# A change to a kernel

A Trainium2 kernel in raw Bass. Each change is traced through the code before it is run; then its result is given, and at the end why.

## The inputs

From the reference program:

~~~python
kernel_name = 'mk_perceiver_d1_seqx_r2_0a805f'
~~~

The reference program's inputs, by name, type and shape:

~~~text
x: float32 [64, 32, 512]
ctx_768: float32 [64, 257, 384]
L0_xattn_w_q: float32 [512, 1024]
L0_xattn_w_k: float32 [384, 1024]
L0_xattn_w_v: float32 [384, 1024]
L0_xattn_w_o: float32 [1024, 512]
L0_xattn_b_o: float32 [512]
L0_attn_w_attn: float32 [512, 1536]
L0_attn_w_proj: float32 [512, 512]
L0_attn_decay_raw: float32 [16]
L0_ffn_w1: float32 [512, 2048]
L0_ffn_b1: float32 [2048]
L0_ffn_w2: float32 [2048, 512]
L0_ffn_b2: float32 [512]
~~~

## The kernel

This version passes the check below. Parts that the changes do not touch are left out, as marked.

~~~python
from contextlib import ExitStack
import concourse.bass as bass
from concourse import mybir
F32 = mybir.dt.float32
F32R = mybir.dt.float32r
F16 = mybir.dt.float16
BF16 = mybir.dt.bfloat16
ALU = mybir.AluOpType
ACT = mybir.ActivationFunctionType
AX = mybir.AxisListType.X
P = 128
BANK = 512
QUAD = 32
HI, LO = 0, 1
# ... lines 15 to 17 left out
B, T, C = 64, 32, 512
S, CC = 257, 384
# ... lines 20 to 22 left out
ROWS = B * T
INNER = HX * DX
DMA = 16
class Room:
# ... lines 27 to 32 left out
    def sb(self, name, shape, dt=F32, side=None):
        return self.stack.enter_context(self.nc.sbuf_tensor(f"{self.name}_{name}", shape, dt, side=side))
    def ring(self, name, n, shape, dt=F32):
        return [self.sb(f"{name}{i}", shape, dt) for i in range(n)]
    def banks(self, name, n):
        t = self.stack.enter_context(
            self.nc.psum_tensor(f"{self.name}_bank_{name}", [P, n, BANK], F32))
        return [t[:, i, :] for i in range(n)]
    def sems(self, *names):
        made = [self.nc.alloc_semaphore(name=f"{self.name}_{n}") for n in names]
        self.used += made
        return made
    def sem_ring(self, name, n):
        return self.sems(*[f"{name}{i}" for i in range(n)])
def f32(ap):
    return ap.bitcast(F32)
def three(a, b):
    return [(a(HI), b(HI)), (a(HI), b(LO)), (a(LO), b(HI))]
def accumulate(e, out, terms):
    last = len(terms) - 1
    for n, (lhsT, rhs) in enumerate(terms):
        made = e.matmul(out, lhsT, rhs, start=n == 0, stop=n == last)
# ... lines 55 to 61 left out
class Scaled:
    def __init__(self, room, ident, ident_ready, banks, moments, z=(), parts=None, side=None):
        self.ident, self.ident_ready, self.banks, self.moments = ident, ident_ready, banks, moments
# ... lines 65 to 69 left out
        self.steps, self.rooted, self.chain, self.turned, self.hi, self.lo = room.sems(
            "ln_steps", "ln_rooted", "ln_chain", "ln_turned", "ln_hi", "ln_lo")
    def part(self, j):
# ... lines 73 to 75 left out
    def guard(self, e, j=0):
        at = self.part(j)
        e.tensor_scalar(self.safe[:, at], self.moments[:, at, 1], EPS, None, ALU.add).then_inc(self.steps, 1)
    def finish(self, e, j=0):
        at, n = self.part(j), 7 * j
# ... lines 81 to 98 left out
    def scale(self, e, i, x):
        for j, (first, _) in enumerate(self.parts):
# ... lines 101 to 104 left out
        e.tensor_scalar(self.home(i), x, self.minus[:, i:i + 1], self.inv[:, i:i + 1],
                        ALU.add, ALU.mult).then_inc(self.chain, 1)
    def turn(self, e, i):
        bank, z = self.banks[i % len(self.banks)], self.home(i)
# ... lines 109 to 111 left out
        if i >= len(self.banks):
            e.wait_ge(self.lo, i - len(self.banks) + 1)
        for k in range(C // P):
            made = e.transpose(bank[:, k * P:(k + 1) * P], z[:, k * P:(k + 1) * P], self.ident[:])
        made.then_inc(self.turned, 1)
    def high(self, e, i, zt, row):
        bank = self.banks[i % len(self.banks)].rearrange("p (k r) -> p k r", k=C // P)
        e.wait_ge(self.turned, i + 1)
        e.activation(zt[:, HI, :, row:row + P], bank, ACT.Copy).then_inc(self.hi, 1)
    def low(self, e, i, zt, row):
        bank = self.banks[i % len(self.banks)].rearrange("p (k r) -> p k r", k=C // P)
        e.wait_ge(self.hi, i + 1)
        e.tensor_tensor(zt[:, LO, :, row:row + P], bank, f32(zt[:, HI, :, row:row + P]),
                        ALU.subtract).then_inc(self.lo, 1)
class FirstRows:
    def __init__(self, nc, stack, ident, ident_ready, moments):
        room = stack.enter_context(Room(nc, "p4a"))
# ... lines 129 to 137 left out
class FirstProducts:
    def __init__(self, nc, stack, ident, ident_ready, moments):
        room = stack.enter_context(Room(nc, "p5a"))
        self.early = 4
        self.w1 = room.sb("w1", [P, 2, C // P, C], F32R, side="right")
        self.zt = room.sb("zt", [P, 2, C // P, self.early * P], F32R, side="right")
        self.norm = Scaled(room, ident, ident_ready, [], moments, parts=[(0, self.early), (self.early, ROWS // P)],
                           side="right")
        self.w_in, self.w_hi, self.w_lo = room.sems("w_in", "w_hi", "w_lo")
def cross_attention(nc, stack, ident, ident_ready, x_rows, w_q, w_k, w_v, w_o, b_o, ctx_dram, q_dram, o_dram,
                    x1_dram, moments, w_attn, w_proj):
    G = 512
    NR, NQ, KT, NM = G // P, ROWS // G, C // P, INNER // P
    GB = 8
    GR = GB * T
# ... lines 153 to 158 stand in the diff
    KEYS = SP * P
    SCALE = DX ** -0.5
    KO, NX = INNER // P, GR // P
    EARLY = 6
    with Room(nc, "p2") as room:
        def carve(within, name, shape, dt=F32):
            return within.enter_context(nc.sbuf_tensor(f"p2_{name}", shape, dt))
        with ExitStack() as first:
            wq = carve(first, "wq", [P, 2, KT, INNER], F32R)
            zts = [carve(first, f"zt{i}", [P, 2, KT, G], F32R) for i in range(2)]
            xs = [carve(first, f"x{i}", [P, C])[:] for i in range(4)]
            raw = [carve(first, f"raw{i}", [P, INNER])[:] for i in range(3)]
            wkr = carve(first, "wk_raw", [P, KC, INNER])
        with ExitStack() as second:
            qo = carve(second, "qo", [P, 2, KC, GB, HX, T], F32R)
        wattn = carve(stack, "wattn", [P, 2, KT, 3 * C], F32R)
        wproj = carve(stack, "wproj", [P, 2, KT, C], F32R)
        ahead = FirstRows(nc, stack, ident, ident_ready, moments)
        third = room.stack
        x1s = [carve(third, f"x1_{i}", [P, C]) for i in range(3)]
        carve(third, "gap", [P, 432])
        with ExitStack() as second:
            wk = carve(second, "wk", [P, 2, NM, CC], F32R)
        wo_early = carve(third, "wo_early", [P, 2, EARLY, C], F32R)
        with ExitStack() as second:
            quad = carve(second, "quad", [P, 2, 2, GR], F32R)
# ... lines 185 to 196 stand in the diff
        os_late = carve(third, "o1", [P, 2, KO, GR], F32R)
        carve(third, "rest_of_wv", [P, 2048])
        o_in, os_ = [o_early, o_late], [os_early, os_late]
        odd = room.sb("odd", [P, KC, B])
        probs_all = room.sb("probs", [P, 6 * S])
        probs = [probs_all[:, i * S:(i + 1) * S] for i in range(6)]
# ... lines 203 to 210 stand in the diff
        small = room.ring("small", 4, [P, 4])
        x_stats = room.ring("x_stats", 2, [P, 6])
        x_moments = room.sb("x_moments", [P, ROWS // P, 2])
        q_hi, q_lo = ([ctx[i][:].rearrange("p s k c -> p (s k c)")[:, j * G:(j + 1) * G] for j in range(3)]
                      for i in range(2))
        z = [probs_all[:, i * C:(i + 1) * C] for i in range(3)]
        b_score, b_mix = room.banks("score", 3), room.banks("mix", KC)
        b_probt, b_turn = (room.banks(n, 1)[0] for n in ("probt", "turn"))
        NS = len(b_score)
        NE = NS + 2 + KC
        TURN, PROBT, MIX = NS, NS + 1, NS + 2
        def edge_bank(g, j):
            at = j % NE
# ... lines 224 to 227 left out
        b_x1 = [edge_bank(NG, j) for j in range(3)]
        b_wk = [b_probt, b_turn]
        ready, = room.sems("exp_ready")
        norm = Scaled(room, ident, ident_ready, b_score[0:2], x_moments, z=z,
                      parts=[(g * NR, (g + 1) * NR) for g in range(NQ)])
        ahead.norm.banks = [b_turn]
        x_in, raw_in, q_out = (room.sem_ring(n, k) for n, k in (("x_in", 4), ("raw_in", 3), ("q_out", 3)))
        x_seen, wk_in, wq_hi, wq_pool, wq_dve, wv_hi, wv_lo = room.sems(
            "x_seen", "wk_in", "wq_hi", "wq_pool", "wq_dve", "wv_hi", "wv_lo")
        wk_turned, wk_hi, wk_lo = room.sems("wk_turned", "wk_hi", "wk_lo")
# ... lines 238 to 243 stand in the diff
            "scored", "topped", "exped", "inverted", "normal")
        probs_turned, probt_hi, probt_lo, mixed, out_hi, out_lo = room.sems(
            "probs_turned", "probt_hi", "probt_lo", "mixed", "out_hi", "out_lo")
        queried, qo_hi, qo_lo, qo_mid, qo_pool, valued, o_half, o_whole = room.sems(
# ... lines 248 to 250 left out
        bias_in, w_hi, w_lo, os_hi, os_lo, os_pool, put, biased, added, x1_seen = room.sems(
# ... lines 252 to 277 left out
        def after_boundary(e, g, bank):
            bank_is_free(e, [u for j, u in enumerate(boundary[g]) if j % NE == bank][-1])
        def before_boundary(e, g, j):
            if j >= NE:
                bank_is_free(e, boundary[g][j - NE])
            elif j < NS and g == 0:
                e.wait_ge(norm.lo, NQ * NR)
                e.wait_ge(lowered, NQ * NM)
# ... lines 286 to 292 stand in the diff
                e.wait_ge(probt_lo, 2 * g * GB)
            elif g == 0:
                e.wait_ge(lowered, NQ * NM - 4 + j - MIX + 1)
            else:
                e.wait_ge(out_lo, KC * (g * GB - 1) + j - MIX + 1)
# ... lines 298 to 301 left out
        blocks = [([head_rows(k // 2 * 4 + k % 2 + i) for i in (0, 2)], wo(k)) for k in range(KO)]
# ... lines 303 to 317 left out
        def outs_are_split(e, g):
            if g == 0:
                e.wait_ge(os_pool, KO // 4)
            e.wait_ge(os_lo, KO // 2 * (g + 1) - KO // 4)
        def load_block(e, k):
            if k == 0:
                e.wait_ge(queried, UNITS * NT * NG)
# ... lines 325 to 329 left out
        def high_block(e, k):
            e.wait_ge(w_in[buffer(k)], DMA * pieces(k))
            e.activation(blocks[k][1][:, HI], w_raw[buffer(k)][:], ACT.Copy).then_inc(w_hi, 1)
        def low_block(e, k):
            e.wait_ge(w_hi, k + 1)
            e.tensor_tensor(blocks[k][1][:, LO], w_raw[buffer(k)][:], f32(blocks[k][1][:, HI]),
                            ALU.subtract).then_inc(w_lo, 1)
        def load_out(e, g):
            if g >= 2:
                outs_are_split(e, g - 2)
            if g == NG - 1:
                for i in range(2):
                    e.wait_ge(o_gone[i], DMA * NG * NT // 2)
            e.dma_start(o_in[g % 2][:], o_dram[:, g * GR:(g + 1) * GR].rearrange(
                "(k p) r -> p k r", p=P)).then_inc(o_got[g % 2], DMA)
        def high_out(e, g, i):
# ... lines 346 to 350 left out
            e.activation(os_[g % 2][:, HI, two, :], o_in[g % 2][:, two, :], ACT.Copy).then_inc(os_hi, 1)
        def low_out(e, g, i, done):
            e.wait_ge(os_hi, KO // 2 * g + i + 1)
            two = slice(2 * i, 2 * i + 2)
            e.tensor_tensor(os_[g % 2][:, LO, two, :], o_in[g % 2][:, two, :], f32(os_[g % 2][:, HI, two, :]),
                            ALU.subtract).then_inc(done, 1)
# ... lines 357 to 367 left out
        def sync(e):
# ... lines 369 to 376 left out
            def store_query(n, g, m):
                rows, cols = slice(m * P, (m + 1) * P), slice(g * G, (g + 1) * G)
                e.wait_ge(copied, n + 1)
# ... lines 380 to 389 stand in the diff
                    e.wait_ge(shifted, b)
                e.dma_start(odd_in[:], ctx_dram[b, KEYS:S, :].to_broadcast([P, CC])).then_inc(odd_got, DMA)
            def load_queries(g, t):
                tile, cols = quads[t % NQB], slice(g * GR, (g + 1) * GR)
                if t == 0:
                    for i in range(3):
                        e.wait_ge(q_out[i], 2 * DMA * len(range(i, (g * GR // G + 1) * NM, 3)))
                    if g > 0:
                        e.wait_ge(queried, UNITS * NT * g)
                elif t == NQB:
                    e.wait_ge(queried, UNITS * (g * NT + 1))
                elif g > 0:
                    e.wait_ge(mixed, KC * (g * GB - 1))
# ... lines 403 to 405 left out
            def store_values(g, t):
                e.wait_ge(o_whole, 2 * (g * NT + t + 1))
                e.dma_start(o_dram[2 * t * P:2 * (t + 1) * P, g * GR:(g + 1) * GR].rearrange(
                    "(s p) r -> p s r", p=P), o_out[t % 2]).then_inc(o_gone[t % 2], DMA)
            for i in range(NR):
# ... lines 411 to 420 stand in the diff
                    for k in range(KC):
                        weights_are_split(e, k + 3 if k + 3 < KT else k)
                        e.dma_start(raw[k], w_v[k * P:(k + 1) * P, :]).then_inc(raw_in[k], DMA)
# ... lines 424 to 428 left out
                if g == 1:
                    for t in range(NQB):
                        load_queries(0, t)
# ... lines 432 to 437 stand in the diff
                        store_values(g - 1, t)
                    elif t == 0:
                        load_queries(g, NQB)
# ... lines 441 to 446 stand in the diff
                        load_queries(g + 1, 1)
                        load_queries(g + 1, 2)
                    if g == NG - 1 and b % GB < EARLY:
                        load_block(e, b % GB)
                if g == NG - 1:
                    e.wait_ge(mixed, KC * B)
                    load_out(e, 0)
                    for k in range(EARLY, KO):
                        load_block(e, k)
            def load_rows(n):
                if n >= 3:
                    e.wait_ge(x1_gone[n % 3], DMA * (n // 3))
# ... lines 459 to 464 stand in the diff
            load_rows(1)
            for g in range(NG):
                for k in later(g):
                    load_block(e, k)
                if g + 2 < NG:
                    load_out(e, g + 2)
                for n in range(g * NX, (g + 1) * NX):
                    e.wait_ge(added, n + 1)
                    e.dma_start(x1_dram[n * P:(n + 1) * P, :], x1s[n % 3][:]).then_inc(x1_gone[n % 3], DMA)
                    if n + 2 < NG * NX:
# ... lines 475 to 481 left out
            for i in range(3):
                e.wait_ge(x1_gone[i], DMA * len(range(i, NG * NX, 3)))
        def gpsimd(e):
# ... lines 485 to 487 left out
            def low_query_weights(k):
                e.wait_ge(wq_hi, k + 1)
                e.tensor_tensor(wq[:, LO, k, :], raw[k % 3], f32(wq[:, HI, k, :]), ALU.subtract).then_inc(wq_pool, 1)
            def split_query(g, t):
                n = g * NT + t
                hi, lo = (qo[:, s, 1, :, 4 * t:4 * t + 3:2, :].rearrange("p b h t -> p h b t") for s in (HI, LO))
                whole = plain[t % 2].rearrange("p (h b t) -> p h b t", h=2, b=GB)
                e.wait_ge(qo_hi, n * UNITS + ASIDE + 1)
                e.tensor_copy(hi, whole).then_inc(qo_mid, 1)
                e.wait_ge(qo_mid, n + 1)
                e.tensor_tensor(lo, whole, f32(hi), ALU.subtract).then_inc(qo_pool, 1)
            def low_value_weights(k):
                e.wait_ge(wv_hi, k + 1)
                e.tensor_tensor(wv[:, k, :, LO, :], raw[k].rearrange("p (h d) -> p h d", d=DX),
                                f32(wv[:, k, :, HI, :]), ALU.subtract).then_inc(wv_lo, 1)
            def shift(b):
                e.wait_ge(ctx_got[b % 2], DMA * (b // 2 + 1))
                e.wait_ge(odd_got, DMA * (b + 1))
                e.tensor_tensor(ctx_in[b % 2][:], ctx_in[b % 2][:], odd_in[:, None, :].to_broadcast(
                    [P, SP, CC]), ALU.subtract).then_inc(shifted, 1)
            def low_context(b):
                e.wait_ge(ctx_hi, b + 1)
                e.tensor_tensor(ctx[b % 2][:, LO], ctx_in[b % 2][:], f32(ctx[b % 2][:, HI]),
                                ALU.subtract).then_inc(ctx_lo, 1)
            def scale(b, tile):
# ... lines 513 to 542 left out
            for n in range(NG * NX):
                e.wait_ge(x1_got[n % 3], DMA * (n // 3 + 1))
                e.tensor_tensor(x1s[n % 3][:], x1s[n % 3][:], bias[:], ALU.add).then_inc(biased, 1)
# ... lines 546 to 549 left out
        def tensor(e):
# ... lines 551 to 557 left out
            def project_first():
                for k in range(KT):
                    weights_are_split(e, k)
                    for m in range(4):
                        for n, (a, b) in enumerate(((HI, HI), (HI, LO), (LO, HI))):
                            made = e.matmul(b_out[m], wq[:, a, k, m * P:(m + 1) * P], zts[0][:, b, k, :],
                                            start=k == 0 and n == 0, stop=k == KT - 1 and n == 2)
                        if k == KT - 1:
# ... lines 566 to 572 stand in the diff
                    made = e.transpose(b_wk[pair % 2][:, k * P:(k + 1) * P],
# ... lines 574 to 606 stand in the diff
                if gb == 0 and tile < NS:
# ... lines 608 to 619 stand in the diff
                else:
                    e.wait_ge(probt_lo, 2 * b + half)
                for i in range(2):
                    n = b * NT + 2 * half + i
                    e.wait_ge(normal, n + 1)
                    for s in range(SP):
                        at = s * 2 * P + i * P
                        made = e.transpose(b_probt[:, at:at + P], probs[n % 6][:, s * P:(s + 1) * P],
                                           ident[:])
                made.then_inc(probs_turned, 1)
            def mix(b, m):
# ... lines 631 to 636 left out
                else:
                    e.wait_ge(out_lo, KC * (b - 1) + m + 1)
# ... lines 639 to 641 left out
            def add_values(g, t, i, side, ks, bank):
                h, cols = 4 * t + 2 * i + side, slice(side * GR, (side + 1) * GR)
                for k in ks:
                    if h == 0:
                        e.wait_ge(out_lo, KC * (g * GB + GB - 1) + k + 1)
# ... lines 647 to 654 left out
            def project_values(g, t, j):
                if t == 1:
                    return
                if g == 0 and t == 0:
                    e.wait_ge(wv_lo, KC)
# ... lines 660 to 664 left out
                for u, (tile, i, bank) in enumerate(two):
# ... lines 666 to 668 left out
                    add_values(g, tile, i, 1, range(KC), bank).then_inc(valued, 1)
            def project_queries(g, t, j):
# ... lines 671 to 673 left out
                for m in range(KC):
# ... lines 675 to 678 left out
                    for i in range(2):
                        part = slice(i * GR, (i + 1) * GR)
                        for n, (a, b) in enumerate(((HI, HI), (HI, LO), (LO, HI))):
                            first = e.matmul(even[:, part], wk[top, a, 2 * t + i, cols], tile[top, b, i, :],
                                             start=n == 0, stop=n == 2)
                            second = e.matmul(odds[:, part], wk[low, a, 2 * t + i, cols], tile[low, b, i, :],
                                              start=n == 0, stop=n == 2)
                    first.then_inc(queried, 1)
                    second.then_inc(queried, 1)
            for i in range(NR):
                norm.turn(e, i)
            e.wait_ge(norm.lo, NR)
            project_first()
            for g in range(NQ):
                if g > 0:
                    e.wait_ge(norm.lo, NR * (g + 1))
                for m in range(4 if g == 0 else 0, NM):
                    project(g, m)
                    for i in turned_at(g, m):
                        norm.turn(e, i)
                    if g == 1:
# ... lines 700 to 707 stand in the diff
                        project_values(g - 1, t, j)
                    else:
                        project_queries(g, t, j)
# ... lines 711 to 727 stand in the diff
                    if not first:
                        mix(b - 1, 1)
                    if last:
                        turn_probs(b, 1)
                    if not first:
                        mix(b - 1, 2)
                    if last:
                        for m in range(KC):
                            mix(b, m)
            e.wait_ge(w_lo, KO)
            for g in range(NG):
                outs_are_split(e, g)
                for n in range(g * NX, (g + 1) * NX):
# ... lines 741 to 748 left out
                    if n in turned_at_tile:
                        if turned_at_tile[n] == 0:
                            after_boundary(e, NG, TURN)
                        ahead.norm.turn(e, turned_at_tile[n])
        def scalar(e):
            def high_query_weights(k):
                e.wait_ge(raw_in[k % 3], DMA * (k // 3 + 1))
                e.activation(wq[:, HI, k, :], raw[k % 3], ACT.Copy).then_inc(wq_hi, 1)
            def high_value_weights(k):
                e.wait_ge(raw_in[k], DMA * (len(range(k, KT, 3)) + 1))
# ... lines 759 to 771 stand in the diff
                if b == 0:
                    for i in range(3):
                        e.wait_ge(q_out[i], 2 * DMA * len(range(i, NQ * NM, 3)))
                e.wait_ge(shifted, b + 1)
                e.activation(ctx[b % 2][:, HI], ctx_in[b % 2][:], ACT.Copy).then_inc(ctx_hi, 1)
            def exponent(b, tile):
# ... lines 778 to 780 left out
                if tile == 0 and b > 0 and b % GB == 0:
                    e.wait_ge(o_gone[1], DMA * NT // 2 * (b // GB))
# ... lines 783 to 787 left out
            def high_probs(b, half):
                if half == 0 and b >= 2:
                    e.wait_ge(mixed, KC * (b - 1))
# ... lines 791 to 793 left out
                e.activation(probt[b % 2][:, HI, :, half * 2 * P:(half + 1) * 2 * P],
                             b_probt.rearrange("p (s r) -> p s r", s=SP), ACT.Copy).then_inc(probt_hi, 1)
            def high_mix(b, m):
                e.wait_ge(mixed, KC * b + m + 1)
                e.activation(qo[:, HI, m, b % GB, :, :].rearrange("p h t -> p (h t)"), b_mix[m],
                             ACT.Identity, bias=odd[:, m, b:b + 1]).then_inc(out_hi, 1)
            def half_value(g, t, j):
                n = g * NT + t
                if n >= 2:
                    e.wait_ge(o_gone[t % 2], DMA * (n // 2))
                for i, (low, high) in enumerate(((0, DX), (DX, 0))):
                    e.wait_ge(valued, 2 * n + i + 1)
                    e.activation(o_out[t % 2][low:low + DX, :, :].rearrange("p h r -> p (h r)"),
                                 edge_bank(g + 1, j + i)[high:high + DX, :], ACT.Copy).then_inc(o_half, 1)
            def high_query(g, t, j):
                if g > 0:
                    e.wait_ge(valued, ((g - 1) * NT + t + 1) * 2)
                for u in range(UNITS):
# ... lines 812 to 814 left out
                    if on_pool(n):
                        if g * NT + t >= 2:
                            e.wait_ge(qo_pool, g * NT + t - 1)
                        e.activation(plain[t % 2], bank, ACT.Copy).then_inc(qo_hi, 1)
                    else:
                        e.activation(
                            qo[:, HI, m, :, 4 * t + side:4 * t + side + 3:2, :].rearrange(
                                "p b h t -> p h b t"),
                            bank.rearrange("p (h b t) -> p h b t", h=2, b=GB), ACT.Copy).then_inc(qo_hi, 1)
# ... lines 824 to 829 left out
            for g in range(NQ):
                for m in range(NM):
# ... lines 832 to 835 left out
                    e.activation(q_hi[n % 3], b_out[n % 4], ACT.Copy).then_inc(copied, 1)
# ... lines 837 to 840 left out
                    if g == 0 and 1 <= m <= KC:
                        high_value_weights(m - 1)
                    if g == 1:
                        e.wait_ge(wk_turned, m + 1)
                        e.activation(wk[:, HI, m, :], b_wk[m % 2][:, 0:CC], ACT.Copy, scale=SCALE).then_inc(wk_hi, 1)
                    if g == 2 and m == 1:
# ... lines 847 to 852 stand in the diff
            e.activation(small[0][:, 3:4], f32(none[:, 0:1]), ACT.Exp).then_inc(ready, 1)
            for g in range(NG + 1):
                for kind, t, j in steps[g]:
# ... lines 856 to 859 left out
                    if g == NG and t == 1:
                        for k in range(EARLY, KO):
# ... lines 862 to 866 left out
                for b in range(g * GB, (g + 1) * GB):
                    first, last, more = b == g * GB, b == (g + 1) * GB - 1, b + 1 < B
# ... lines 869 to 904 left out
        def vector(e):
            def stats(i):
                e.wait_ge(x_in[i % 4], DMA * (i // 4 + 1))
                e.bn_stats(x_stats[i % 2][:], xs[i % 4]).then_inc(x_seen, 1)
                e.wait_ge(x_seen, 2 * i + 1)
                e.bn_aggr(x_moments[:, i, :], x_stats[i % 2][:]).then_inc(x_seen, 1)
# ... lines 911 to 922 stand in the diff
                    e.wait_ge(normal, n - 3)
                e.wait_ge(scored, n + 1)
                e.tensor_reduce(small[n % 4][:, 0:1], b_score[n % NS][:, 0:S], AX, ALU.max,
# ... lines 926 to 930 left out
            def low_probs(b, half):
                e.wait_ge(probt_hi, 2 * b + half + 1)
                hi, lo = (probt[b % 2][:, s, :, half * 2 * P:(half + 1) * 2 * P] for s in (HI, LO))
                e.tensor_tensor(lo, b_probt.rearrange("p (s r) -> p s r", s=SP), f32(hi),
                                ALU.subtract).then_inc(probt_lo, 1)
            def low_mix(b, m):
                e.wait_ge(out_hi, KC * b + m + 1)
                hi, lo = (qo[:, s, m, b % GB, :, :].rearrange("p h t -> p (h t)") for s in (HI, LO))
                e.scalar_tensor_tensor(out=lo, in0=b_mix[m], scalar=odd[:, m, b:b + 1], in1=f32(hi),
                                       op0=ALU.add, op1=ALU.subtract).then_inc(out_lo, 1)
            def whole_value(g, t, j):
                for i, low in enumerate((0, DX)):
# ... lines 943 to 945 left out
                    e.tensor_tensor(both, edge_bank(g + 1, j + i)[mine, :], both, ALU.add).then_inc(o_whole, 1)
            def low_query(g, t, j):
                for u in range(UNITS):
# ... lines 949 to 952 left out
                    hi, lo = (qo[:, s, m, :, 4 * t + side:4 * t + side + 3:2, :].rearrange(
                        "p b h t -> p h b t") for s in (HI, LO))
                    e.tensor_tensor(
                        lo, edge_bank(g, j + u).rearrange("p (h b t) -> p h b t", h=2, b=GB),
                        f32(hi), ALU.subtract).then_inc(qo_lo, 1)
# ... lines 958 to 966 left out
            for g in range(NQ):
                for m in range(NM):
# ... lines 969 to 976 left out
                    e.tensor_tensor(q_lo[n % 3], b_out[n % 4], f32(q_hi[n % 3]), ALU.subtract).then_inc(lowered, 1)
# ... lines 978 to 980 left out
                        norm.low(e, i, zts[(g + 1) % 2], i % NR * P)
                    if g == 1:
                        e.wait_ge(wk_hi, m + 1)
# ... lines 984 to 991 stand in the diff
                        whole_value(g - 1, t, j)
                    else:
                        low_query(g, t, j)
                    if g == NG and t == 1:
                        for k in range(EARLY, KO):
                            low_block(e, k)
                        for i in range(KO // 4):
                            low_out(e, 0, i, os_lo)
                if g == NG:
# ... lines 1001 to 1006 stand in the diff
                        low_probs(b - 1, 1)
                    top(b, 1)
                    if more:
# ... lines 1010 to 1015 stand in the diff
                    if more:
                        low_turned(b + 1, 1)
                    if not first:
                        low_mix(b - 1, 0)
                    low_probs(b, 0)
                    if not first:
# ... lines 1022 to 1027 stand in the diff
                        for m in range(KC):
                            low_mix(b, m)
                    if g == NG - 1 and 1 <= b % GB <= EARLY:
                        low_block(e, b % GB - 1)
            for g in range(NG):
                if g + 1 < NG:
                    for i in range(KO // 2):
                        low_out(e, g + 1, i, os_lo)
                for n in range(g * NX, (g + 1) * NX):
                    e.wait_ge(put, n + 1)
                    e.wait_ge(biased, n + 1)
                    e.tensor_tensor(x1s[n % 3][:], b_x1[n % 3], x1s[n % 3][:], ALU.add).then_inc(added, 1)
# ... lines 1040 to 1059 left out
def self_attention(nc, ahead, after, x1_dram, wattn, wproj, decay_raw, w_1, x2_dram, x2_moments, ended):
    G = ahead.group
    NR, NT, KT = G // P, ROWS // P, C // P
    NB = P // T
    HG = P // DS
    NM = HS // HG
    SCALE = 1.0 / float(DS) ** 0.5
    parts = [slice(j * QUAD, (j + 1) * QUAD) for j in range(NB)]
    with Room(nc, "p4") as room:
# ... lines 1069 to 1086 left out
        after.norm.z = norm.z
        mm = room.banks("mm", 3)
        blocks = room.stack.enter_context(nc.psum_tensor("p4_bank_blocks", [P, NB, NM, HG, T], F32))
        y_in, y_out = (room.sem_ring(n, 3) for n in ("y_in", "y_out"))
        counted, decay_in, made, logged = room.sems("counted", "decay_in", "mask_made", "mask_logged")
        queried, q_hi, q_lo, keyed, k_hi, k_lo = room.sems("queried", "q_hi", "q_lo", "keyed", "k_hi", "k_lo")
        valued, v_hi, v_lo = room.sems("valued", "v_hi", "v_lo")
        scored, masked, topped, less, exped, summed, inverted, normal, flipped = room.sems(
# ... lines 1095 to 1110 left out
        def bank_is_free(e, kind, n):
            at = use_at[kind, n]
# ... lines 1113 to 1339 left out
        def vector(e):
            def low_slice(kind, s, tiles, seen, done):
                half = slice(2 * (s % 2), 2 * (s % 2) + 2)
                hi, lo = (tiles[s // 2 % 2][:, h, half, :].rearrange("p m r -> p (m r)") for h in (HI, LO))
# ... lines 1344 to 1432 left out
def feed_forward(nc, ahead, x2_dram, w_1, b_1, w_2, b_2, out_rows):
    G = 512
    NR, NG = G // P, ROWS // G
# ... lines 1436 to 1442 left out
    NT = NG * KF
    PAIR = QUAD + 1
    with Room(nc, "p5") as room:
# ... lines 1446 to 1451 left out
        minus, last, base, quarter, scratch = (
# ... lines 1453 to 1476 left out
        blocks = []
# ... lines 1478 to 1503 left out
        def x_is_in(e, kind, i):
            at = x_at[kind, i]
            e.wait_ge(x_in[at % len(xs)], DMA * (at // len(xs) + 1))
        norm.banks, norm.place = room.banks("turn", 1), lambda i: x_of("z", i)
        def sync(e):
# ... lines 1509 to 1530 left out
            at = 0
# ... lines 1532 to 1618 left out
        def scalar(e):
# ... lines 1620 to 1630 left out
            for n in range(NT + 1):
# ... lines 1632 to 1649 left out
                if n >= 1:
# ... lines 1651 to 1653 left out
                    e.activation(ht[(n - 1) % 2][:, HI, :], m_[(n - 1) % SETS][:], ACT.Identity,
                                 bias=minus[:]).then_inc(h_hi, 1)
# ... lines 1656 to 1723 left out
def build(nc, x, ctx_768, L0_xattn_w_q, L0_xattn_w_k, L0_xattn_w_v, L0_xattn_w_o, L0_xattn_b_o,
# ... lines 1725 to 1732 left out
    with ExitStack() as kept:
        x1_moments, x2_moments = (kept.enter_context(nc.sbuf_tensor(
            n, [P, ROWS // P, 2], F32)) for n in ("x1_moments", "x2_moments"))
        ident = kept.enter_context(nc.sbuf_tensor("ident", [P, P], F32))
# ... lines 1737 to 1749 left out
def kernel(**inputs):
# ... lines 1751 to 1756 left out
    for name in _INS:
        a = _np.ascontiguousarray(inputs[name])
        arrays[f"in_{name}_dram"] = a
        args.append(nc.dram_tensor(f"in_{name}_dram", a.shape, _mybir.dt.from_np(a.dtype), kind="ExternalInput").ap())
    for i, (shape, dtype) in enumerate(_OUTS):
        dt = _mybir.dt.from_np(_np.dtype(dtype))
        args.append(nc.dram_tensor(f"out_{i}_dram", shape, dt, kind="ExternalOutput").ap())
# ... lines 1764 to 1767 left out
~~~

## The check

Each version is built for the chip and then run in the instruction-level simulator with its race detector on. The run must end, and the outputs must be finite and agree with the reference within bounds. A version can fail by a data race, a semaphore race, a deadlock, NaN or inf, wrong values, a read of memory that it has not written, or a refusal by the build. The simulator fills memory that was never written with NaN and refuses most reads of bytes that still belong to an earlier tile.

## Change 1, to the kernel above

~~~diff
--- before.py
+++ after.py
@@ -153,6 +153,7 @@
     KC = CC // P
     SP = S // P
     HT = P // T
+    NQD = P // QUAD
     NT = HX // HT
     NG = B // GB
     ROW = NT * P
@@ -185,12 +186,15 @@
             ctx_in = [carve(second, f"ctx_in{i}", [P, SP, CC]) for i in range(2)]
             odd_in = carve(second, "odd_in", [P, CC])
             ctx = [carve(second, f"ctx{i}", [P, 2, SP, CC], F32R) for i in range(2)]
-            ctxt = carve(second, "ctxt", [P, 2, 2, KC, KEYS], F32R)
+            ctxt = [carve(second, "ctxt0", [P, 2, KC, KEYS], F32R)]
+            with ExitStack() as boundaries:
+                o_first = carve(boundaries, "o_out", [P, 2, GR])
+            ctxt.append(carve(second, "ctxt1", [P, 2, KC, KEYS], F32R))
             probt = [carve(second, f"probt{i}", [P, 2, SP, ROW], F32R) for i in range(2)]
         w_raw = [carve(third, f"w_raw{i}", [P, C]) for i in range(4)]
         wo_late = carve(third, "wo_late", [P, 2, KO - EARLY, C], F32R)
-        o_early, os_early = carve(third, "o_in0", [P, KO, GR]), carve(third, "o0", [P, 2, KO, GR], F32R)
-        o_late, bias = carve(third, "o_in1", [P, KO, GR]), carve(third, "bias", [P, C])
+        o_early, o_late = (carve(third, f"o_in{i}", [P, KO, GR]) for i in range(2))
+        os_early, bias = carve(third, "o0", [P, 2, KO, GR], F32R), carve(third, "bias", [P, C])
         carve(third, "rest", [P, 384])
         with ExitStack() as second:
             wv = carve(second, "wv", [P, KC, HX, 2, DX], F32R)
@@ -203,8 +207,10 @@
         quads = [quad[:], *(probt[0][:].rearrange("p s k r -> p (s k r)")[:, i * 4 * GR:(i + 1) * 4 * GR].rearrange(
             "p (s u r) -> p s u r", s=2, u=2) for i in range(2))]
         NQB = len(quads)
-        none = room.sb("none", [P, P], F32R)
-        o_out = [room.sb("o_out", [P, 2, GR])[:], probs_all[:, 4 * S:4 * S + 2 * GR].rearrange(
+        none = room.sb("none", [P, 2], F32R)
+        blocks_in = room.sb("blocks_in", [P, SP * NQD, KC, QUAD])
+        odd_minus = room.sb("odd_minus", [P, KC, B])
+        o_out = [o_first[:], probs_all[:, 4 * S:4 * S + 2 * GR].rearrange(
             "p (h r) -> p h r", h=2)]
         plain = [probs_all[:, i * 2 * GR:(i + 1) * 2 * GR] for i in range(2)]
         x1_stats = room.ring("x1_stats", 2, [P, 6])
@@ -238,6 +244,7 @@
         projected, copied, lowered = room.sems("projected", "copied", "lowered")
         none_set, odds_got, odds_turned, odds_out = room.sems("none_set", "odds_got", "odds_turned", "odds_out")
         ctx_got, q_got, o_gone = (room.sem_ring(n, k) for n, k in (("ctx_got", 2), ("q_got", NQB), ("o_gone", 2)))
+        blocks_got, = room.sems("blocks_got")
         odd_got, shifted, turned, ctxt_hi, ctxt_lo, ctx_hi, ctx_lo = room.sems(
             "odd_got", "shifted", "turned", "ctxt_hi", "ctxt_lo", "ctx_hi", "ctx_lo")
         scored, topped, exped, inverted, normal = room.sems(
@@ -286,7 +293,7 @@
             elif j < NS:
                 e.wait_ge(exped, NT * g * GB)
             elif j == TURN:
-                e.wait_ge(ctxt_lo, 2 * min(g * GB + 1, B))
+                e.wait_ge(ctxt_lo, KC * min(g * GB + 1, B))
             elif j == PROBT and g == 0:
                 e.wait_ge(wk_lo, NM)
             elif j == PROBT:
@@ -380,10 +387,16 @@
                 e.dma_start(q_dram[HI, rows, cols], f32(q_hi[n % 3])).then_inc(q_out[n % 3], DMA)
                 e.wait_ge(lowered, n + 1)
                 e.dma_start(q_dram[LO, rows, cols], f32(q_lo[n % 3])).then_inc(q_out[n % 3], DMA)
+            def load_blocks(b):
+                if b >= 1:
+                    e.wait_ge(turned, KC * b)
+                for q in range(NQD):
+                    e.dma_start(blocks_in[q * QUAD:(q + 1) * QUAD, :, :, :].rearrange("p i j c -> p i (j c)"),
+                                ctx_dram[b, 0:KEYS, q * KC * QUAD:(q + 1) * KC * QUAD].rearrange(
+                                    "(i p) n -> p i n", p=QUAD)).then_inc(blocks_got, DMA)
             def load_context(b):
                 if b >= 2:
                     e.wait_ge(ctx_lo, b - 1)
-                    e.wait_ge(turned, 2 * (b - 1))
                 e.dma_start(ctx_in[b % 2][:], ctx_dram[b, 0:KEYS, :].rearrange(
                     "(s p) c -> p s c", p=P)).then_inc(ctx_got[b % 2], DMA)
                 if b >= 1:
@@ -411,10 +424,17 @@
                 load_x(i)
             for k in range(KT):
                 load_query_weights(k)
-            e.dma_start(wkr[:], w_k.rearrange("(k p) n -> p k n", p=P)).then_inc(wk_in, DMA)
+            for q in range(NQD):
+                e.dma_start(wkr[q * QUAD:(q + 1) * QUAD], w_k[q * KC * QUAD:(q + 1) * KC * QUAD, :].rearrange(
+                    "(j c) n -> c j n", c=QUAD)).then_inc(wk_in, DMA)
             for i in range(NR, 2 * NR):
                 load_x(i)
             e.dma_start(ctx_in[1][0:B, 0, :], ctx_dram[:, KEYS, :]).then_inc(odds_got, DMA)
+            for k in range(KC):
+                e.dma_start(ctx_in[1][0:B, 1, k * P:(k + 1) * P].rearrange("b (q c) -> b q c", q=NQD),
+                            ctx_dram[:, KEYS, :].rearrange("b (q j c) -> j b q c", j=KC, c=QUAD)[k]).then_inc(
+                                odds_got, DMA)
+            load_blocks(0)
             load_context(0)
             for g in range(NQ):
                 if g == 0:
@@ -432,6 +452,7 @@
                 if g == 2:
                     e.wait_ge(odds_turned, 1)
                     load_context(1)
+            load_blocks(1)
             for g in range(NG + 1):
                 for kind, t, _ in steps[g]:
                     if kind == "o":
@@ -441,6 +462,7 @@
                 for b in range(g * GB, (g + 1) * GB if g < NG else 0):
                     if b + 2 < B:
                         load_context(b + 2)
+                        load_blocks(b + 2)
                     if b % GB == GB - 2 and g + 1 < NG:
                         load_queries(g + 1, 0)
                     if b % GB == GB - 1 and g + 1 < NG:
@@ -459,6 +481,7 @@
                     e.wait_ge(x1_seen, 2 * (n - 2))
                 e.dma_start(x1s[n % 3][:], x_rows[n * P:(n + 1) * P, :]).then_inc(x1_got[n % 3], DMA)
             e.wait_ge(valued, 2 * NT * NG)
+            e.wait_ge(o_gone[0], DMA * NG * NT // 2)
             load_out(e, 1)
             load_rows(0)
             e.dma_start(bias[:], b_o[None, :].to_broadcast([P, C])).then_inc(bias_in, DMA)
@@ -566,7 +589,7 @@
                             made.then_inc(projected, 1)
             def turn_weights(pair):
                 if pair == 0:
-                    e.wait_ge(wk_in, DMA)
+                    e.wait_ge(wk_in, NQD * DMA)
                 if pair >= 2:
                     e.wait_ge(wk_lo, pair - 1)
                 for k in range(KC):
@@ -574,33 +597,18 @@
                                        wkr[:, k, pair * P:(pair + 1) * P], ident[:])
                 made.then_inc(wk_turned, 1)
             def turn_odds():
-                e.wait_ge(odds_got, DMA)
+                e.wait_ge(odds_got, (1 + KC) * DMA)
                 e.wait_ge(wk_lo, NM)
-                for k in range(KC):
-                    made = e.transpose(b_turn[:, k * B:(k + 1) * B], ctx_in[1][0:B, 0, k * P:(k + 1) * P],
-                                       ident[0:B, 0:B])
+                for s in range(2):
+                    for k in range(KC):
+                        made = e.transpose(b_turn[:, (s * KC + k) * B:(s * KC + k + 1) * B],
+                                           ctx_in[1][0:B, s, k * P:(k + 1) * P], ident[0:B, 0:B])
                 made.then_inc(odds_turned, 1)
-            def turn_context(b, part):
-                blocks = (0, 1) if part == 0 else (2,)
-                if part == 0:
-                    e.wait_ge(shifted, b + 1)
-                if part == 0 and b % GB == 1:
-                    after_boundary(e, b // GB, TURN)
-                elif b == 0 and part == 0:
-                    e.wait_ge(odds_out, 1)
-                elif 2 * b + part > 0:
-                    e.wait_ge(ctxt_lo, 2 * b + part)
-                for k in blocks:
-                    for s in range(SP):
-                        at = (k % 2) * KEYS + s * P
-                        made = e.transpose(b_turn[:, at:at + P], ctx_in[b % 2][:, s, k * P:(k + 1) * P],
-                                           ident[:])
-                made.then_inc(turned, 1)
             def scores(b, tile):
                 g, n, gb = b // GB, b * NT + tile, b % GB
                 heads = slice(tile * HT, (tile + 1) * HT)
                 if tile == 0:
-                    e.wait_ge(ctxt_lo, 2 * (b + 1))
+                    e.wait_ge(ctxt_lo, KC * (b + 1))
                 if gb == 0:
                     e.wait_ge(qo_lo, low_count((g * NT + tile + 1) * UNITS - 1))
                     e.wait_ge(qo_pool, g * NT + tile + 1)
@@ -608,12 +616,13 @@
                     after_boundary(e, g, tile)
                     if n == 0:
                         e.wait_ge(none_set, 1)
-                    e.matmul(b_score[n % NS][:, KEYS:KEYS + 2], none[:], none[:, 0:2], start=True, stop=True)
+                    e.matmul(b_score[n % NS][:, KEYS:KEYS + 2], wv[:, 0, 0, :, :].rearrange("p s d -> p (s d)"), none[:],
+                             start=True, stop=True)
                 else:
                     e.wait_ge(exped, n - NS + 1)
                 accumulate(e, b_score[n % NS][:, 0:KEYS], [x for k in range(KC) for x in three(
                     lambda h, k=k: qo[:, h, k, gb, heads, :].rearrange("p h t -> p (h t)"),
-                    lambda h, k=k: ctxt[:, b % 2, h, k, :])]).then_inc(scored, 1)
+                    lambda h, k=k: ctxt[b % 2][:, h, k, :])]).then_inc(scored, 1)
             def turn_probs(b, half):
                 if b % GB == 0 and half == 0:
                     after_boundary(e, b // GB, PROBT)
@@ -700,8 +709,6 @@
                         turn_weights(m)
                     if g == 2 and m == 0:
                         turn_odds()
-            turn_context(0, 0)
-            turn_context(0, 1)
             for g in range(NG + 1):
                 for kind, t, j in steps[g]:
                     if kind == "o":
@@ -711,17 +718,13 @@
                 if g == NG:
                     break
                 for b in range(g * GB, (g + 1) * GB):
-                    first, last, more = b == g * GB, b == (g + 1) * GB - 1, b + 1 < B
+                    first, last = b == g * GB, b == (g + 1) * GB - 1
                     scores(b, 0)
                     if not first:
                         turn_probs(b - 1, 1)
-                    if more:
-                        turn_context(b + 1, 0)
                     scores(b, 1)
                     scores(b, 2)
                     scores(b, 3)
-                    if more:
-                        turn_context(b + 1, 1)
                     if not first:
                         mix(b - 1, 0)
                     turn_probs(b, 0)
@@ -759,13 +762,16 @@
                 e.activation(wv[:, k, :, HI, :], raw[k].rearrange("p (h d) -> p h d", d=DX),
                              ACT.Copy).then_inc(wv_hi, 1)
             def high_turned(b, part):
-                blocks = slice(0, 2) if part == 0 else slice(2, 3)
+                if part == 0 and b == 0:
+                    e.wait_ge(odds_out, 2)
                 if part == 0 and b >= 2:
                     e.wait_ge(scored, NT * (b - 1))
-                e.wait_ge(turned, 2 * b + part + 1)
-                wide = (2 - part) * KEYS
-                e.activation(ctxt[:, b % 2, HI, blocks, :].rearrange("p k s -> p (k s)"),
-                             b_turn[:, 0:wide], ACT.Copy).then_inc(ctxt_hi, 1)
+                if part == 0 and b % GB == 1 and b > GB:
+                    e.wait_ge(o_gone[0], DMA * NT // 2 * (b // GB))
+                e.wait_ge(turned, KC * b + part + 2)
+                for k in (0, 1) if part == 0 else (2,):
+                    e.activation(ctxt[b % 2][:, HI, k, :], b_turn[:, (k % 2) * KEYS:(k % 2 + 1) * KEYS],
+                                 ACT.Identity, bias=odd_minus[:, k, b:b + 1]).then_inc(ctxt_hi, 1)
             def high_context(b):
                 if b >= 2:
                     e.wait_ge(mixed, KC * (b - 1))
@@ -847,6 +853,8 @@
                         e.wait_ge(odds_turned, 1)
                         e.activation(odd[:].rearrange("p k b -> p (k b)"), b_turn[:, 0:KC * B],
                                      ACT.Copy).then_inc(odds_out, 1)
+                        e.activation(odd_minus[:].rearrange("p k b -> p (k b)"), b_turn[:, KC * B:2 * KC * B],
+                                     ACT.Copy, scale=-1.0).then_inc(odds_out, 1)
             high_turned(0, 0)
             high_turned(0, 1)
             e.wait_ge(none_set, 1)
@@ -911,12 +919,25 @@
             def low_query_weights(k):
                 e.wait_ge(wq_hi, k + 1)
                 e.tensor_tensor(wq[:, LO, k, :], raw[k % 3], f32(wq[:, HI, k, :]), ALU.subtract).then_inc(wq_dve, 1)
+            def turn_context(b, part):
+                for k in (0, 1) if part == 0 else (2,):
+                    if b == 0 and k == 0:
+                        e.wait_ge(odds_out, 2)
+                    elif b % GB == 1 and k == 0:
+                        after_boundary(e, b // GB, TURN)
+                    elif k != 1:
+                        e.wait_ge(ctxt_lo, KC * b + k)
+                    if k == 0:
+                        e.wait_ge(blocks_got, NQD * DMA * (b + 1))
+                    e.transpose(b_turn[:, (k % 2) * KEYS:(k % 2 + 1) * KEYS].rearrange("p (i c) -> p i c", c=QUAD),
+                                blocks_in[:, :, k, :]).then_inc(turned, 1)
             def low_turned(b, part):
-                blocks = slice(0, 2) if part == 0 else slice(2, 3)
-                e.wait_ge(ctxt_hi, 2 * b + part + 1)
-                wide = (2 - part) * KEYS
-                hi, lo = (ctxt[:, b % 2, s, blocks, :].rearrange("p k s -> p (k s)") for s in (HI, LO))
-                e.tensor_tensor(lo, b_turn[:, 0:wide], f32(hi), ALU.subtract).then_inc(ctxt_lo, 1)
+                e.wait_ge(ctxt_hi, KC * b + part + 2)
+                for k in (0, 1) if part == 0 else (2,):
+                    e.scalar_tensor_tensor(
+                        out=ctxt[b % 2][:, LO, k, :], in0=b_turn[:, (k % 2) * KEYS:(k % 2 + 1) * KEYS],
+                        scalar=odd_minus[:, k, b:b + 1], in1=f32(ctxt[b % 2][:, HI, k, :]), op0=ALU.add,
+                        op1=ALU.subtract).then_inc(ctxt_lo, 1)
             def top(b, tile):
                 n = b * NT + tile
                 if n >= 4:
@@ -984,8 +1005,9 @@
                         e.scalar_tensor_tensor(out=wk[:, LO, m, :], in0=b_wk[m % 2][:, 0:CC], scalar=SCALE,
                                                in1=f32(wk[:, HI, m, :]), op0=ALU.mult,
                                                op1=ALU.subtract).then_inc(wk_lo, 1)
-            low_turned(0, 0)
-            low_turned(0, 1)
+            for part in range(2):
+                turn_context(0, part)
+                low_turned(0, part)
             for g in range(NG + 1):
                 for kind, t, j in steps[g]:
                     if kind == "o":
@@ -1001,6 +1023,8 @@
                     break
                 for b in range(g * GB, (g + 1) * GB):
                     first, last, more = b == g * GB, b == (g + 1) * GB - 1, b + 1 < B
+                    if first:
+                        turn_context(b + 1, 0)
                     top(b, 0)
                     invert(b, 0)
                     if not first:
@@ -1010,6 +1034,8 @@
                         low_turned(b + 1, 0)
                     top(b, 2)
                     invert(b, 1)
+                    if more:
+                        turn_context(b + 1, 1)
                     top(b, 3)
                     invert(b, 2)
                     invert(b, 3)
@@ -1022,6 +1048,8 @@
                         low_mix(b - 1, 1)
                     if last:
                         low_probs(b, 1)
+                    if not last and b + 2 < B:
+                        turn_context(b + 2, 0)
                     if not first:
                         low_mix(b - 1, 2)
                     if last:
~~~

### Trace

1. The hunks in order.
 - NQD = 128/32 = 4.
 - ctxt becomes two tiles; o_out[0] is carved at ctxt1's start; o_in1 and o0 swap places.
 - none shrinks to [P,2]; blocks_in and odd_minus are new; blocks_got is new.
 - The TURN bank guard counts by KC = 3.
 - load_blocks is added; load_context loses its `turned` wait; wkr is loaded by four DMAs; odds gain a permuted copy.
 - Sync places load_blocks; load_out(1) gains an o_gone[0] wait.
 - PE drops turn_context, turns six odd pieces, and zeroes column KEYS with wv as weights.
 - ACT's high_turned adds a bias per k; odd_minus is produced.
 - DVE gets turn_context and a fused low_turned.

2. Carved bytes, with KO=8, NT=4, INNER=1024 (inferred from EARLY=6, the four score tiles and `h = 4 * t + 2 * i + side`). Relative to quad: quad 0-4096, ctx_in 4096-10240, odd_in to 11776, ctx to 24064, ctxt0 to 30208, ctxt1 to 36352, probt to 52736. o_first is 30208-32256, which is ctxt1's HI half, k=0 and k=1. On the late side: w_raw to 8192, wo_late to 16384, o_in0 to 24576, o_in1 to 32768, o0 to 49152, bias to 51200, rest to 52736. The totals agree.

3. Who may disturb the o_first/ctxt1 alias? At boundary 1, scores(7) has read ctxt1. half_value writes after `valued`, which PE increments later in its program, and matmuls complete in order. DVE's reads of HI precede the ctxt_lo that scores waited for. The next writer is high_turned(9,0), with `o_gone[0], DMA * NT // 2 * (b // GB)` = 32; stores t=0 and t=2 give 2*16 = 32. For b=57 the wait is 224, seven groups. b=8 goes to ctxt0. Sync issues those stores in steps[1], before its b=8 work, so ACT's wait can be met.

4. Late overlaps: o_in1 covers most of ctxt0, part of ctxt1, and o_first. load_out(1) follows `valued` for all groups and `o_gone[0], DMA * NG * NT // 2` = 256, the complete count. o0 now reaches probt1, which b=63 uses. Its input o_in0 is loaded only after `mixed, KC * B`, so a splitter that works on loaded data comes after all mixes; high_out's own wait is left out.

5. Does the permutation agree? blocks_in[32q+p, i, j, c] = ctx[32i+p, 96q+32j+c]. The Vector transpose works in 32×32 blocks (the Trainium skill, VectorE: DVE Perf Modes), so output partition 32q+c, column 32i+p is channel 96q+32k+c, key 32i+p. wkr[32q+c, j] is w_k row 96q+32j+c, and odd_minus uses `b (q j c) -> j b q c`, index k. All three match. Mix and wv stay in natural order with `odd`. Input [128,8,32] and output [128,8,32] agree; the output is fp32, legal in PSUM, with one tensor input from SBUF.

6. Values: HI = round(turned − odd), LO = (turned − odd) − HI. The old path subtracted odd_in in SBUF first; same quantity. Low's operands are one PSUM tensor, one SBUF tensor and a pointer scalar, which is legal.

7. odds: four DMAs, wait 64. They write ctx_in[1] slots 0 and 1, above the first-stage buffers as far as the printed sizes place them; load_context(1) waits odds_turned. PE writes 2*3*64 = 384 columns of b_turn. ACT increments odds_out twice; both high_turned(0,0) and DVE's first turn wait for 2, covering odd_minus reads as well.

8. Bank b_turn by hand. b=0: DVE k=0 and k=1, turned 2; ACT waits 0+0+2, ctxt_hi 2; low waits 2, ctxt_lo 2; k=2 waits `ctxt_lo, KC * b + k` = 2, reuses half 0, turned 3; ACT part 1 waits 3; low waits ctxt_hi 3. So ACT never reads while DVE writes this bank, and the two never read it together. b=9, k=0 takes after_boundary(1). b=10, k=0 waits ctxt_lo 30. k=1 follows on the same queue. The last, b=63, is turned first in iteration 61 and then in 62.

9. Is DVE ever ahead into a boundary? At b=6 it turns (8,0), at b=7 (8,1); (9,0) comes under `if first` after the boundary. PE's guard at boundary 1 is ctxt_lo 27 = contexts 0..8, exactly those turned. At g=NG, 3*64 = 192 is the final total.

10. blocks_in has one buffer and one semaphore. load_blocks(b) waits turned 3b, and the turn of b-1 waited 64*b, so no two loads share the count in flight. Middle: sync b=6 does load_blocks(8) at turned 24, reached by DVE's turn(7,1) in iteration 6, before turn(8,0). No cycle. load_blocks(1) waits turned 3, available after DVE's start-up turns and before steps[0].

11. Sync in iteration b first waits in load_context(b+2) for ctx_lo b+1 and shifted b+2. Could DVE's turn(b+2,0), waiting on that load, block them? Context b's split needs mix(b-2), from an earlier iteration, and `shifted, b + 1`; DVE has already done low_mix(b-1,1). Pool's and ACT's exact orders are left out, but nothing printed makes them need DVE's remaining low_mix(b-1,2) for that. ACT's part 1 now needs turned from DVE after invert(b,1); formerly PE turned after scores(b,3). ACT's order of exponents is left out; the printed DVE order has low_turned(b+1,1) later than invert(b,1) in any case.

12. load_context no longer needs `turned`: the readers of context b-2 in ctx_in are ACT and Pool, closed by `ctx_lo, b - 1`. PE lost `shifted`, but its remaining reads of ctx are of the split copies.

13. The zeroing matmul reads wv[:,0,0] at b=0, whereas `wv_lo, KC` stands in project_values for g=0, reached only in steps[1]. Is it unordered? For gb==0 PE first waits `qo_pool, g * NT + tile + 1`. Pool writes wv LO after wv_hi, and split_query comes later if its calls run in the natural order (calls left out). Each Q7 core processes in sequence and completion needs all eight, so that wait covers wv. The first wv wait on PE is thus indirect. Values are finite weights times zero; shapes [128,128] and [128,2], both F32R.

14. Space: none −504, blocks_in +3072, odd_minus +768, o_out −2048: +1288 bytes per partition. FirstRows and Scaled sizes are left out, so no total can be formed; growth is small.

15. Weighing: counts, aliases, permutation and bank use all close. The riskiest new access is the o_first alias over ctxt1, closed by the o_gone[0] wait in high_turned; next the wv read, closed through qo_pool. Space and unseen call orders stay residual. The forecast is that it passes.

Verdict before the run: it passes the check (chance of passing: 80 in 100).

### Result

The version passed the check. It also gave the right result on a Trainium2 chip.

## Why change 1 passed

A near version failed with a data race:

~~~text
PsumBankConflict: PSUM bank conflict (core 0): Activation READ(p2_bank_turn) and the earlier DVE WRITE(p2_bank_turn) both use PSUM bank 7, partitions 0-31, and nothing orders them: the earlier instruction is DVE instruction #123 and engine Activation is only synchronized with DVE instructions through #122.
Prior Instruction I-11607 : DVE StreamTranspose out=[dt.float32@p2_bank_turn_set+256:[[512, 128], [1, 256]]] in=[dt.float32@p2_blocks_in_set+32:[[768, 128], [96, 8], [1, 32]]]  update:S[p2_turned]++1
[cut]
~~~

From that version to this one:

~~~diff
--- before.py
+++ after.py
@@ -194,6 +194,6 @@
         w_raw = [carve(third, f"w_raw{i}", [P, C]) for i in range(4)]
         wo_late = carve(third, "wo_late", [P, 2, KO - EARLY, C], F32R)
-        o_early, os_early = carve(third, "o_in0", [P, KO, GR]), carve(third, "o0", [P, 2, KO, GR], F32R)
-        o_late, bias = carve(third, "o_in1", [P, KO, GR]), carve(third, "bias", [P, C])
+        o_early, o_late = (carve(third, f"o_in{i}", [P, KO, GR]) for i in range(2))
+        os_early, bias = carve(third, "o0", [P, 2, KO, GR], F32R), carve(third, "bias", [P, C])
         carve(third, "rest", [P, 384])
         with ExitStack() as second:
@@ -482,4 +482,5 @@
                 e.dma_start(x1s[n % 3][:], x_rows[n * P:(n + 1) * P, :]).then_inc(x1_got[n % 3], DMA)
             e.wait_ge(valued, 2 * NT * NG)
+            e.wait_ge(o_gone[0], DMA * NG * NT // 2)
             load_out(e, 1)
             load_rows(0)
@@ -768,6 +769,6 @@
                 if part == 0 and b % GB == 1 and b > GB:
                     e.wait_ge(o_gone[0], DMA * NT // 2 * (b // GB))
+                e.wait_ge(turned, KC * b + part + 2)
                 for k in (0, 1) if part == 0 else (2,):
-                    e.wait_ge(turned, KC * b + k + 1)
                     e.activation(ctxt[b % 2][:, HI, k, :], b_turn[:, (k % 2) * KEYS:(k % 2 + 1) * KEYS],
                                  ACT.Identity, bias=odd_minus[:, k, b:b + 1]).then_inc(ctxt_hi, 1)
@@ -932,6 +933,6 @@
                                 blocks_in[:, :, k, :]).then_inc(turned, 1)
             def low_turned(b, part):
+                e.wait_ge(ctxt_hi, KC * b + part + 2)
                 for k in (0, 1) if part == 0 else (2,):
-                    e.wait_ge(ctxt_hi, KC * b + k + 1)
                     e.scalar_tensor_tensor(
                         out=ctxt[b % 2][:, LO, k, :], in0=b_turn[:, (k % 2) * KEYS:(k % 2 + 1) * KEYS],
~~~

The easiest place to break is the single PSUM bank `b_turn`. DVE's new `turn_context` writes two 256-column halves of it one after the other, and ACT's `high_turned` reads them. Different columns do not help: the PSUM page says any two engines on one bank and quadrant collide, and the message applies that rule to bank 7, partitions 0-31.

The line that keeps it right is `e.wait_ge(turned, KC * b + part + 2)`, placed before the loop over k. For b=0, part 0 it demands `turned` 2, so both transposes have finished before ACT reads either half. `e.wait_ge(ctxt_hi, KC * b + part + 2)` does the same for DVE's `low_turned` against ACT's two reads.

The near version waited inside the loop with `KC * b + k + 1`. The k=0 read then needed only `turned` 1, while the k=1 transpose could still be writing. The message fits: the prior instruction writes `p2_bank_turn_set+256` from `p2_blocks_in_set+32`, which is k=1, and Activation is synchronized only through DVE instruction #122, one before #123. The ACT instruction is cut, so likely it is the k=0 activation of the same context. The `ctxt_hi` half of the fault, and the o_in1/o0 swap with its `o_gone[0]` wait, have no message of their own (not run separately).

The trace in hindsight. The forecast was right. Step 8 decided it: `turned` 2 before ACT's part 0 and `ctxt_hi` 2 before DVE's low, with the bank never shared. Step 10 also holds: `load_blocks(b)` waits for `turned` 3b, which follows the turn of b-1, and that turn waited for 64*b on `blocks_got`, so no two loads share the count in flight. Step 13 rested on Pool's left-out call order, step 11 on left-out ACT and Pool order, step 2 on inferred sizes, step 14 on left-out space. The pass settles space and, for the simulator, the checked ordering; the separate chip run gave right values.

To carry over. When transposes into a PSUM bank move to another engine and are issued in pieces, check that each reader on a different engine waits for every piece written to that bank in a quadrant it reads that does not itself wait for the read, not just the piece it reads, and likewise for the next engine after the reader.
